# A change to a kernel

A Trainium2 kernel in Tile for eight cores. Each change is traced through the code before it is run; then its result is given, and at the end why.

## The inputs

From the reference program:

~~~python
kernel_name = 'mk_flamingo_gated_d2_seqx_r4_f70459'
~~~

The reference program's inputs, by name, type and shape, before any split over the cores:

~~~text
x: bfloat16 [4, 512, 256]
ctx_768: bfloat16 [4, 64, 192]
g_xattn: bfloat16 [2]
g_ffn: bfloat16 [2]
L0_xattn_Wq: bfloat16 [256, 256]
L0_xattn_bq: bfloat16 [256]
L0_xattn_Wk: bfloat16 [192, 256]
L0_xattn_bk: bfloat16 [256]
L0_xattn_Wv: bfloat16 [192, 256]
L0_xattn_bv: bfloat16 [256]
L0_xattn_Wo: bfloat16 [256, 256]
L0_xattn_bo: bfloat16 [256]
L0_ffn_Wg: bfloat16 [8, 256]
L0_ffn_bg: bfloat16 [8]
L0_ffn_w1: bfloat16 [8, 512, 256]
L0_ffn_w2: bfloat16 [8, 256, 256]
L1_xattn_w_q: bfloat16 [256, 1024]
L1_xattn_w_k: bfloat16 [192, 1024]
L1_xattn_w_v: bfloat16 [192, 1024]
L1_xattn_w_out: bfloat16 [1024, 256]
L1_xattn_b_out: bfloat16 [256]
L1_ffn_Win: bfloat16 [256, 64]
L1_ffn_bin_: bfloat16 [64]
L1_ffn_W1: bfloat16 [64, 16]
L1_ffn_b1: bfloat16 [64, 16]
L1_ffn_W2: bfloat16 [64, 16]
L1_ffn_b2: bfloat16 [64]
L1_ffn_Wout: bfloat16 [64, 256]
L1_ffn_bout: bfloat16 [256]
~~~

## The kernel

This version passes the check below.

~~~python
import concourse.bass as bass
import concourse.tile as tile
from concourse import mybir
from concourse.masks import make_identity
BF = mybir.dt.bfloat16
FH = mybir.dt.float16
F32 = mybir.dt.float32
AF = mybir.ActivationFunctionType
ALU = mybir.AluOpType
AX = mybir.AxisListType
CLAMP = 10000.0
EPS = 1e-5
REDO_ENGINES = (mybir.EngineType.PE, mybir.EngineType.DVE, mybir.EngineType.Activation, mybir.EngineType.Pool)
def input_shard_spec():
    return {
        "x": (("core_a", "core_b"), "hbm", None),
        "ctx_768": (("core_a", "core_b"), None, None),
    }
def kernel(tc: tile.TileContext, ins: dict, outs: list) -> None:
    nc = tc.nc
    out = outs[0]
    with (
        tc.sbuf_pool(name="cst", bufs=1) as cst,
        tc.sbuf_pool(name="wrk", bufs=3) as wrk,
        tc.psum_pool(name="ps", bufs=3) as psp,
        tc.psum_pool(name="pacc", bufs=1) as pacc,
    ):
        def ct(shape, dt=BF, name=None):
            return cst.tile(shape, dt, name=name + ("x" if ex[0] else ""))
        def wt(shape, dt=BF, name=None):
            return wrk.tile(shape, dt, name=f"{name}_{cur[0]}")
        cur = [0]
        ex = [False]
        def ps(dt=F32):
            return psp.tile([128, 512 if dt == F32 else 1024], dt, name="ps", tag=f"ps{cur[0]}")
        def pa():
            return pacc.tile([128, 512], F32, name="acc", tag=f"acc{cur[0]}")
        mm = nc.tensor.matmul
        row = lambda ap: ap.rearrange("(o n) -> o n", o=1)
        x_sb = ct([128, 2, 256], BF, "x_sb")
        nc.sync.dma_start(out=x_sb[:], in_=ins["x"].rearrange("b (t p) d -> p (b t) d", t=2))
        ctx_sb = ct([64, 192], BF, "ctx_sb")
        nc.scalar.dma_start(out=ctx_sb[:], in_=ins["ctx_768"].rearrange("b k c -> (b k) c"))
        wk0 = ct([96, 2, 256], BF, "wk0")
        nc.sync.dma_start(out=wk0[:], in_=ins["L0_xattn_Wk"].rearrange("(k p) n -> p k n", p=96))
        wq0 = ct([128, 2, 256], BF, "wq0")
        nc.sync.dma_start(out=wq0[:], in_=ins["L0_xattn_Wq"].rearrange("(k p) n -> p k n", p=128))
        bqk = ct([128, 2, 2], BF, "bqk")
        nc.scalar.dma_start(out=bqk[:, 1, :], in_=ins["L0_xattn_bk"].rearrange("(k p) -> p k", p=128))
        nc.scalar.dma_start(out=bqk[:, 0, :], in_=ins["L0_xattn_bq"].rearrange("(k p) -> p k", p=128))
        wv0 = ct([96, 2, 256], BF, "wv0")
        nc.sync.dma_start(out=wv0[:], in_=ins["L0_xattn_Wv"].rearrange("(k p) n -> p k n", p=96))
        rows = ct([1, 3, 256], BF, "rows")
        nc.scalar.dma_start(out=rows[:, 0, :], in_=row(ins["L0_xattn_bv"]))
        nc.scalar.dma_start(out=rows[:, 1, :], in_=row(ins["L0_xattn_bo"]))
        wo0 = ct([128, 2, 256], BF, "wo0")
        nc.sync.dma_start(out=wo0[:], in_=ins["L0_xattn_Wo"].rearrange("(k p) n -> p k n", p=128))
        g_sb = ct([128, 4], BF, "g_sb")
        wg = ct([128, 2, 8], BF, "wg")
        bgr = ct([1, 8], BF, "bgr")
        def loads_a():
            nc.gpsimd.dma_start(out=g_sb[:, 0:2], in_=row(ins["g_xattn"]).broadcast_to([128, 2]))
            nc.gpsimd.dma_start(out=g_sb[:, 2:4], in_=row(ins["g_ffn"]).broadcast_to([128, 2]))
            for k in range(2):
                nc.gpsimd.dma_start(out=wg[:, k, :], in_=ins["L0_ffn_Wg"][:, k * 128:(k + 1) * 128].rearrange("e p -> p e"))
            nc.gpsimd.dma_start(out=bgr[:], in_=row(ins["L0_ffn_bg"]))
        w1t = [ct([128, 2, 1024], BF, f"w1t{i}") for i in range(4)]
        w2t = [ct([128, 2, 512], BF, f"w2t{i}") for i in range(4)]
        w1f = ins["L0_ffn_w1"].rearrange("e f d -> (e f) d")
        w2f = ins["L0_ffn_w2"].rearrange("e d f -> (e d) f")
        for i in range(4):
            nc.sync.dma_start_transpose(out=w1t[i][:], in_=w1f[i * 1024:(i + 1) * 1024, :])
            nc.sync.dma_start_transpose(out=w2t[i][:], in_=w2f[i * 512:(i + 1) * 512, :])
        wq1t = ct([128, 8, 256], BF, "wq1t")
        nc.sync.dma_start_transpose(out=wq1t[:], in_=ins["L1_xattn_w_q"][:, :])
        wk1 = ct([96, 2, 1024], BF, "wk1")
        nc.sync.dma_start(out=wk1[:], in_=ins["L1_xattn_w_k"].rearrange("(k p) n -> p k n", p=96))
        wv1 = ct([96, 2, 1024], BF, "wv1")
        nc.sync.dma_start(out=wv1[:], in_=ins["L1_xattn_w_v"].rearrange("(k p) n -> p k n", p=96))
        wo1 = ct([128, 8, 256], BF, "wo1")
        nc.sync.dma_start(out=wo1[:], in_=ins["L1_xattn_w_out"].rearrange("(k p) n -> p k n", p=128))
        win = ct([128, 2, 64], BF, "win")
        nc.sync.dma_start(out=win[:], in_=ins["L1_ffn_Win"].rearrange("(k p) n -> p k n", p=128))
        w1s = ct([64, 16], BF, "w1s")
        e1 = ct([65, 64, 16], BF, "e1")
        nc.sync.dma_start(out=e1[64:65].rearrange("p m i -> p (m i)"), in_=ins["L1_ffn_b1"].rearrange("m i -> (m i)").rearrange("(o n) -> o n", o=1))
        wout = ct([65, 256], BF, "wout")
        nc.sync.dma_start(out=wout[0:64, :], in_=ins["L1_ffn_Wout"][:, :])
        nc.sync.dma_start(out=wout[64:65, :], in_=row(ins["L1_ffn_bout"]))
        cols64 = ct([64, 2], BF, "cols64")
        w2c = ct([128, 8], BF, "w2c")
        def loads_b():
            nc.gpsimd.dma_start(out=w2c[:], in_=ins["L1_ffn_W2"].rearrange("(c m) i -> (m i) c", c=8))
            nc.gpsimd.dma_start(out=w1s[:], in_=ins["L1_ffn_W1"][:, :])
            nc.gpsimd.dma_start(out=rows[:, 2, :], in_=row(ins["L1_xattn_b_out"]))
            nc.gpsimd.dma_start(out=cols64[:, 0:1], in_=ins["L1_ffn_bin_"].rearrange("(p o) -> p o", o=1))
            nc.gpsimd.dma_start(out=cols64[:, 1:2], in_=ins["L1_ffn_b2"].rearrange("(p o) -> p o", o=1))
        ones = ct([128, 128], BF, "ones")
        nc.vector.memset(ones[:], 1.0)
        eps = ct([128, 1], F32, "eps")
        nc.vector.memset(eps[:], EPS)
        ident = ct([128, 128], BF, "ident")
        make_identity(nc, ident[:])
        idh = ct([128, 128], FH, "idh")
        nc.vector.tensor_copy(idh[:], ident[:])
        m16 = ct([128, 8], BF, "m16")
        nc.gpsimd.affine_select(out=m16[:], in_=ones[:, :8], pattern=[[-16, 8]], compare_op=ALU.is_ge, fill=0.0, base=0, channel_multiplier=1)
        nc.gpsimd.affine_select(out=m16[:], in_=m16[:], pattern=[[16, 8]], compare_op=ALU.is_ge, fill=0.0, base=15, channel_multiplier=-1)
        iota8 = ct([128, 8], F32, "iota8")
        nc.gpsimd.iota(iota8[:], pattern=[[1, 8]], base=0, channel_multiplier=0, allow_small_or_imprecise_dtypes=True)
        mhalf = ct([128, 1], F32, "mhalf")
        nc.vector.memset(mhalf[:], -0.5)
        tg = ct([128, 4], F32, "tg")
        rs0 = ct([128, 2, 16, 1], F32, "rs0")
        rs1 = ct([128, 2, 16], BF, "rs1")
        tq = ct([128, 2], F32, "tq")
        blk = ct([128, 2], BF, "blk")
        nc.vector.memset(blk[:], 0.0)
        nc.vector.memset(blk[0:64, 0:1], 1.0)
        nc.vector.memset(blk[64:128, 1:2], 1.0)
        def gates():
            nc.scalar.activation(tg[:], g_sb[:], AF.Tanh)
            nc.vector.tensor_scalar(out=tq[:, 0:1], in0=tg[:, 2:3], scalar1=0.25, scalar2=None, op0=ALU.mult)
            nc.vector.tensor_scalar(out=tq[:, 1:2], in0=tg[:, 2:3], scalar1=-0.25, scalar2=None, op0=ALU.mult)
        def layernorm_T(xin, nm, dt):
            st = wt([128, 6], F32, "st")
            mv = wt([128, 2], F32, "mv")
            nc.vector.bn_stats(out=st[:], in_=xin)
            nc.vector.bn_aggr(out=mv[:], in_=st[:])
            rs = wt([128, 1], F32, "rs")
            nc.gpsimd.tensor_tensor(out=rs[:], in0=mv[:, 1:2], in1=eps[:], op=ALU.add)
            nc.gpsimd.tensor_tensor(out=rs[:], in0=rs[:], in1=mhalf[:], op=ALU.pow)
            y = wt([128, 256], dt, "y" + str(dt))
            yT = ct([128, 2, 128], dt, nm)
            nc.vector.tensor_scalar(out=y[:], in0=xin, scalar1=mv[:, 0:1], scalar2=rs[:], op0=ALU.subtract, op1=ALU.mult)
            p = ps(dt)
            for k in range(2):
                nc.tensor.transpose(p[:, k * 128:(k + 1) * 128], y[:, k * 128:(k + 1) * 128], (idh if dt == FH else ident)[:])
            nc.scalar.copy(yT[:].rearrange("p k t -> p (k t)"), p[:, :256])
            return yT
        ctxT = ct([96, 2, 2, 64], BF, "ctxT")
        p = ps(BF)
        for k in range(2):
            nc.tensor.transpose(p[:96, k * 64:(k + 1) * 64], ctx_sb[:, k * 96:(k + 1) * 96], ident[:64, :64])
        for r in range(2):
            nc.vector.tensor_copy(ctxT[:, :, r, :], p[:96, :128].rearrange("p (k n) -> p k n", k=2))
        k0T = ct([128, 2, 64], F32, "k0T")
        k0bd = ct([128, 2, 8, 64], FH, "k0bd")
        p = ps()
        for m in range(2):
            for k in range(2):
                mm(p[:, m * 64:(m + 1) * 64], lhsT=wk0[:, k, m * 128:(m + 1) * 128], rhs=ctxT[:, k, 0, :], start=k == 0, stop=k == 1)
        for m in range(2):
            nc.vector.tensor_scalar(out=k0T[:, m, :], in0=p[:, m * 64:(m + 1) * 64], scalar1=bqk[:, 1, m:m + 1], scalar2=0.25, op0=ALU.add, op1=ALU.mult)
            nc.vector.tensor_tensor(out=k0bd[:, m], in0=k0T[:, m, :].unsqueeze(1).broadcast_to([128, 8, 64]),
                                    in1=m16[:].unsqueeze(2).broadcast_to([128, 8, 64]), op=ALU.mult)
        v0x = ct([128, 8, 2, 17], FH, "v0x")
        nc.vector.memset(v0x[:], 0.0)
        p = ps()
        mm(p[:, :256], lhsT=ones[0:1, :128], rhs=rows[:, 0, :], start=True, stop=False)
        for k in range(2):
            mm(p[:, :256], lhsT=ctxT[:, k].rearrange("p a b -> p (a b)"), rhs=wv0[:, k, :], start=False, stop=k == 1)
        pv = p[:, :256].rearrange("p (i h d) -> p i h d", i=8, h=2)
        for hh in range(2):
            s = slice(hh * 64, hh * 64 + 64)
            nc.vector.tensor_copy(v0x[s, :, hh, 0:16], pv[s, :, hh, :])
            nc.vector.memset(v0x[s, :, hh, 16:17], 1.0)
        def softmax_rows(pscore, eT, clip):
            p3 = pscore[:].rearrange("p (h k) -> p h k", h=8)
            sc = wt([128, 8, 64], F32, "sc")
            if clip:
                nc.vector.tensor_scalar(out=sc[:], in0=p3, scalar1=CLAMP, scalar2=-CLAMP, op0=ALU.min, op1=ALU.max)
            else:
                nc.vector.tensor_copy(sc[:], p3)
            mx = wt([128, 8, 1], F32, "mx")
            nc.vector.tensor_reduce(out=mx[:], in_=sc[:], axis=AX.X, op=ALU.max)
            nc.vector.tensor_tensor(out=sc[:], in0=sc[:], in1=mx[:].broadcast_to([128, 8, 64]), op=ALU.subtract)
            nc.scalar.activation(sc[:], sc[:], AF.Exp)
            sm = wt([128, 8, 1], F32, "sm")
            nc.vector.tensor_reduce(out=sm[:], in_=sc[:], axis=AX.X, op=ALU.add)
            nc.vector.reciprocal(out=sm[:], in_=sm[:])
            pn = wt([128, 8, 64], BF, "pn")
            nc.vector.tensor_tensor(out=pn[:], in0=sc[:], in1=sm[:].broadcast_to([128, 8, 64]), op=ALU.mult)
            pt = ps(BF)
            for c in range(4):
                nc.tensor.transpose(pt[:, c * 128:(c + 1) * 128], pn[:, 2 * c:2 * c + 2, :].rearrange("p h k -> p (h k)"), ident[:])
            nc.vector.tensor_copy(eT, pt[:, :512])
        X1, X2, X3, ZT = {}, {}, {}, {}
        def l0(t):
            xin = x_sb[:, t, :]
            yT = layernorm_T(xin, f"y0T{t}", FH)
            qT = ct([128, 2, 128], FH, f"q0T{t}")
            p = ps()
            for m in range(2):
                for k in range(2):
                    mm(p[:, m * 128:(m + 1) * 128], lhsT=wq0[:, k, m * 128:(m + 1) * 128], rhs=yT[:, k, :], start=k == 0, stop=k == 1)
            for m in range(2):
                nc.scalar.activation(qT[:, m, :], p[:, m * 128:(m + 1) * 128], AF.Identity, bias=bqk[:, 0, m:m + 1])
            eT = ct([128, 8, 128], BF, f"e0T{t}")
            po = pa()
            for hf in range(2):
                p = ps()
                ej = eT[:, hf * 4:(hf + 1) * 4, :].rearrange("p c t -> p (c t)")
                if ex[0]:
                    mm(p[:], lhsT=qT[:, hf, :], rhs=k0bd[:, hf].rearrange("p h k -> p (h k)"), start=True, stop=True)
                    softmax_rows(p, ej, True)
                else:
                    for c in range(4):
                        mm(p[:, c * 128:(c + 1) * 128], lhsT=k0bd[:, hf, 2 * c:2 * c + 2, :].rearrange("p h k -> p (h k)"), rhs=qT[:, hf, :], start=True, stop=True)
                    nc.scalar.activation(ej, p[:], AF.Exp)
                for c in range(4):
                    i = hf * 4 + c
                    mm(po[:, i * 34:(i + 1) * 34], lhsT=eT[:, i, :], rhs=v0x[:, i].rearrange("p h d -> p (h d)"), start=True, stop=True)
            p17 = po[:, :272].rearrange("p (h d) -> p h d", d=17)
            rc = rs0[:, t]
            nc.vector.reciprocal(out=rc, in_=p17[:, :, 16:17])
            o = wt([128, 16, 16], FH, "o")
            nc.vector.tensor_tensor(out=o[:], in0=p17[:, :, 0:16], in1=rc.broadcast_to([128, 16, 16]), op=ALU.mult)
            pt = ps(FH)
            for k in range(2):
                nc.tensor.transpose(pt[:, k * 128:(k + 1) * 128], o[:, k * 8:(k + 1) * 8, :].rearrange("p h d -> p (h d)"), idh[:])
            oT = wt([128, 2, 128], FH, "oT")
            nc.scalar.copy(oT[:].rearrange("p k t -> p (k t)"), pt[:, :256])
            p = ps()
            mm(p[:, :256], lhsT=ones[0:1, :128], rhs=rows[:, 1, :], start=True, stop=False)
            for k in range(2):
                mm(p[:, :256], lhsT=oT[:, k, :], rhs=wo0[:, k, :], start=False, stop=k == 1)
            X1[t] = ct([128, 256], F32, f"x1{t}")
            nc.vector.scalar_tensor_tensor(out=X1[t][:], in0=p[:, :256], scalar=tg[:, 0:1], in1=xin, op0=ALU.mult, op1=ALU.add)
        CB = {}
        def router(t):
            zT = ZT[t] = layernorm_T(X1[t][:], f"zT{t}", FH)
            lg = ps()
            mm(lg[:, :8], lhsT=ones[0:1, :128], rhs=bgr[:], start=True, stop=False)
            for k in range(2):
                mm(lg[:, :8], lhsT=zT[:, k, :], rhs=wg[:, k, :], start=False, stop=k == 1)
            mx8 = wt([128, 8], F32, "mx8")
            nc.vector.max(out=mx8[:], in_=lg[:, :8])
            ix8 = wt([128, 8], mybir.dt.uint32, "ix8")
            nc.vector.max_index(out=ix8[:], in_max=mx8[:], in_values=lg[:, :8])
            fx = wt([128, 2], F32, "fx")
            nc.vector.tensor_copy(fx[:], ix8[:, 0:2])
            dl = wt([128, 1], F32, "dl")
            nc.vector.tensor_tensor(out=dl[:], in0=mx8[:, 0:1], in1=mx8[:, 1:2], op=ALU.subtract)
            th = wt([128, 1], F32, "thr")
            nc.scalar.activation(th[:], dl[:], AF.Tanh, scale=0.5)
            w01 = wt([128, 2], F32, "w01")
            nc.vector.tensor_scalar(out=w01[:, 0:1], in0=th[:], scalar1=tq[:, 0:1], scalar2=tq[:, 0:1], op0=ALU.mult, op1=ALU.add)
            nc.vector.tensor_scalar(out=w01[:, 1:2], in0=th[:], scalar1=tq[:, 1:2], scalar2=tq[:, 0:1], op0=ALU.mult, op1=ALU.add)
            c0 = wt([128, 2, 8], F32, "c0")
            for j in range(2):
                nc.vector.tensor_scalar(out=c0[:, j, :], in0=iota8[:], scalar1=fx[:, j:j + 1], scalar2=w01[:, j:j + 1], op0=ALU.is_equal, op1=ALU.mult)
            cmb = wt([128, 8], BF, "cmb")
            nc.vector.tensor_tensor(out=cmb[:], in0=c0[:, 0, :], in1=c0[:, 1, :], op=ALU.add)
            cb = CB[t] = ct([128, 8, 128], BF, f"cb{t}")
            for j in range(2):
                p = ps()
                for u in range(4):
                    e = 4 * j + u
                    mm(p[:, u * 128:(u + 1) * 128], lhsT=cmb[:, e:e + 1].broadcast_to([128, 128]), rhs=ident[:], start=True, stop=True)
                nc.scalar.copy(cb[:, 4 * j:4 * j + 4, :].rearrange("p u t -> p (u t)"), p[:])
        def moe(t):
            acc = pa()
            zT, cb = ZT[t], CB[t]
            for e in range(8):
                p = ps()
                for c in range(4):
                    for k in range(2):
                        col = (e % 2) * 512 + c * 128
                        mm(p[:, c * 128:(c + 1) * 128], lhsT=w1t[e // 2][:, k, col:col + 128], rhs=zT[:, k, :], start=k == 0, stop=k == 1)
                th = wt([128, 256], F32, "th")
                nc.scalar.activation(th[:], p[:, 0:256], AF.Tanh, scale=0.5)
                u = wt([128, 2, 128], BF, "u")
                nc.scalar.copy(u[:].rearrange("p c t -> p (c t)"), p[:, 256:512])
                nc.gpsimd.tensor_tensor(out=u[:], in0=u[:], in1=cb[:, e, :].unsqueeze(1).broadcast_to([128, 2, 128]), op=ALU.mult)
                s = wt([128, 256], BF, "s")
                nc.vector.scalar_tensor_tensor(out=s[:], in0=th[:], scalar=1.0, in1=p[:, 0:256], op0=ALU.add, op1=ALU.mult)
                a = wt([128, 256], BF, "a")
                nc.vector.tensor_tensor(out=a[:], in0=s[:], in1=u[:].rearrange("p c t -> p (c t)"), op=ALU.mult)
                for c in range(2):
                    mm(acc[:, :256], lhsT=a[:, c * 128:(c + 1) * 128], rhs=w2t[e // 2][:, c, (e % 2) * 256:(e % 2 + 1) * 256],
                       start=(e == 0 and c == 0), stop=(e == 7 and c == 1))
            X2[t] = ct([128, 256], F32, f"x2{t}")
            nc.vector.tensor_tensor(out=X2[t][:], in0=acc[:, :256], in1=X1[t][:], op=ALU.add)
        a1 = ct([128, 2, 1024], BF, "a1")
        vw1 = ct([128, 8, 256], BF, "vw1")
        w2bd = ct([128, 8, 64], BF, "w2bd")
        def pre1():
            k1bd = ct([128, 8, 2, 64], BF, "k1bd")
            v1bd = ct([128, 8, 2, 64], BF, "v1bd")
            for (bd, w, sc_) in ((k1bd, wk1, 0.125), (v1bd, wv1, 1.0)):
                nc.gpsimd.memset(bd[:], 0.0)
                p = ps()
                for i in range(8):
                    for k in range(2):
                        mm(p[:, i * 64:(i + 1) * 64], lhsT=w[:, k, i * 128:(i + 1) * 128], rhs=ctxT[:, k, 0, :], start=k == 0, stop=k == 1)
                p3 = p[:].rearrange("p (i n) -> p i n", i=8)
                for hh in range(2):
                    s = slice(hh * 64, hh * 64 + 64)
                    nc.scalar.activation(bd[s, :, hh, :], p3[s], AF.Copy, scale=sc_)
            for c in range(2):
                for h2 in range(2):
                    p = ps()
                    for i in range(4):
                        ii = h2 * 4 + i
                        mm(p[:, i * 128:(i + 1) * 128], lhsT=wq1t[:, ii, c * 128:(c + 1) * 128], rhs=k1bd[:, ii].rearrange("p h k -> p (h k)"), start=True, stop=True)
                    nc.vector.tensor_copy(a1[:, c, h2 * 512:(h2 + 1) * 512], p[:])
            for j in range(4):
                p = ps()
                for u in range(2):
                    i = 2 * j + u
                    mm(p[:, u * 256:(u + 1) * 256], lhsT=v1bd[:, i].rearrange("p h k -> p (h k)"), rhs=wo1[:, i, :], start=True, stop=True)
                nc.scalar.copy(vw1[:, 2 * j:2 * j + 2, :].rearrange("p u t -> p (u t)"), p[:])
            nc.gpsimd.affine_select(out=e1[:64], in_=w1s[:].unsqueeze(1).broadcast_to([64, 64, 16]), pattern=[[-1, 64], [0, 16]],
                                    compare_op=ALU.is_equal, fill=0.0, base=0, channel_multiplier=1)
            nc.gpsimd.affine_select(out=w2bd[:], in_=w2c[:].unsqueeze(2).broadcast_to([128, 8, 64]), pattern=[[128, 8], [-16, 64]],
                                    compare_op=ALU.is_ge, fill=0.0, base=0, channel_multiplier=1)
            nc.gpsimd.affine_select(out=w2bd[:], in_=w2bd[:], pattern=[[-128, 8], [16, 64]],
                                    compare_op=ALU.is_ge, fill=0.0, base=15, channel_multiplier=-1)
        def l1(t):
            yT = layernorm_T(X2[t][:], f"y1T{t}", BF)
            pT = ct([128, 8, 128], BF, f"p1T{t}")
            if ex[0]:
                for hf in range(2):
                    p = ps()
                    for k in range(2):
                        mm(p[:], lhsT=yT[:, k, :], rhs=a1[:, k, hf * 512:(hf + 1) * 512], start=k == 0, stop=k == 1)
                    softmax_rows(p, pT[:, hf * 4:(hf + 1) * 4, :].rearrange("p c t -> p (c t)"), False)
            else:
                eT = ct([128, 8, 128], BF, f"e1T{t}")
                psm = pa()
                for hf in range(2):
                    p = ps()
                    for c in range(4):
                        i = hf * 4 + c
                        for k in range(2):
                            mm(p[:, c * 128:(c + 1) * 128], lhsT=a1[:, k, i * 128:(i + 1) * 128], rhs=yT[:, k, :], start=k == 0, stop=k == 1)
                    nc.scalar.activation(eT[:, hf * 4:(hf + 1) * 4, :].rearrange("p c t -> p (c t)"), p[:], AF.Exp)
                    for c in range(4):
                        i = hf * 4 + c
                        mm(psm[:, 2 * i:2 * i + 2], lhsT=eT[:, i, :], rhs=blk[:], start=True, stop=True)
                with nc.allow_low_precision("softmax normaliser used as a matmul operand"):
                    nc.vector.reciprocal(out=rs1[:, t], in_=psm[:, :16])
                rcb = wt([128, 16, 64], BF, "rcb")
                nc.vector.tensor_copy(rcb[:], rs1[:, t].unsqueeze(2).broadcast_to([128, 16, 64]))
                for hf in range(2):
                    p = ps()
                    for c in range(4):
                        i = hf * 4 + c
                        mm(p[:, c * 128:(c + 1) * 128], lhsT=rcb[:, 2 * i:2 * i + 2, :].rearrange("p h k -> p (h k)"), rhs=ident[:], start=True, stop=True)
                    sl = slice(hf * 4, (hf + 1) * 4)
                    nc.vector.tensor_tensor(out=pT[:, sl, :].rearrange("p c t -> p (c t)"), in0=p[:], in1=eT[:, sl, :].rearrange("p c t -> p (c t)"), op=ALU.mult)
            acc = pa()
            mm(acc[:, :256], lhsT=ones[0:1, :128], rhs=rows[:, 2, :], start=True, stop=False)
            for i in range(8):
                mm(acc[:, :256], lhsT=pT[:, i, :], rhs=vw1[:, i, :], start=False, stop=i == 7)
            X3[t] = ct([128, 256], F32, f"x3{t}")
            nc.vector.scalar_tensor_tensor(out=X3[t][:], in0=acc[:, :256], scalar=tg[:, 1:2], in1=X2[t][:], op0=ALU.mult, op1=ALU.add)
        MINE = {t: ct([128, 256], BF, f"mine{t}") for t in range(2)}
        def ffn(t):
            wT = layernorm_T(X3[t][:], f"w3T{t}", BF)
            sT = wt([65, 128], BF, "sT")
            nc.gpsimd.memset(sT[64:65, :], 1.0)
            p = ps()
            for k in range(2):
                mm(p[:64, :128], lhsT=win[:, k, :], rhs=wT[:, k, :], start=k == 0, stop=k == 1)
            nc.scalar.activation(sT[:64, :], p[:64, :128], AF.Identity, bias=cols64[:, 0:1])
            hT = wt([128, 8, 128], BF, "hT")
            pg = pa()
            for j in range(2):
                p = ps()
                for u in range(4):
                    c = 4 * j + u
                    mm(p[:, u * 128:(u + 1) * 128], lhsT=e1[:, c * 8:(c + 1) * 8, :].rearrange("p m i -> p (m i)"), rhs=sT[:], start=True, stop=True)
                hj = hT[:, 4 * j:4 * j + 4, :].rearrange("p c t -> p (c t)")
                if j == 0:
                    nc.scalar.activation(hj, p[:], AF.Relu)
                else:
                    nc.vector.tensor_scalar(out=hj, in0=p[:], scalar1=0.0, scalar2=None, op0=ALU.max)
                for u in range(4):
                    c = 4 * j + u
                    mm(pg[:64, :128], lhsT=w2bd[:, c, :], rhs=hT[:, c, :], start=c == 0, stop=c == 7)
            gT = wt([65, 128], BF, "gT")
            nc.gpsimd.memset(gT[64:65, :], 1.0)
            nc.scalar.activation(gT[:64, :], pg[:64, :128], AF.Identity, bias=cols64[:, 1:2])
            p = ps()
            mm(p[:, :256], lhsT=gT[:], rhs=wout[:], start=True, stop=True)
            nc.vector.scalar_tensor_tensor(out=MINE[t][:], in0=p[:, :256], scalar=tg[:, 3:4], in1=X3[t][:], op0=ALU.mult, op1=ALU.add)
        def run(fn, t):
            cur[0] = t
            fn(t)
        loads_a()
        gates()
        run(l0, 0)
        run(l0, 1)
        run(router, 0)
        run(moe, 0)
        loads_b()
        run(router, 1)
        pre1()
        run(l1, 0)
        run(ffn, 0)
        run(moe, 1)
        run(l1, 1)
        run(ffn, 1)
        ck = ct([128, 64], F32, "ck")
        cb_ = ct([128, 64], BF, "ckb")
        for (v, o) in ((rs0[:].rearrange("p t h o -> p (t h o)"), 0), (rs1[:].rearrange("p t h -> p (t h)"), 32)):
            nc.gpsimd.tensor_scalar(out=ck[:, o:o + 32], in0=v, scalar1=1e15, scalar2=1e-30, op0=ALU.min, op1=ALU.max)
            nc.vector.tensor_tensor(out=cb_[:, o:o + 32], in0=ck[:, o:o + 32], in1=v, op=ALU.not_equal)
        p = ps()
        mm(p[0:1, :64], lhsT=ones[:, 0:1], rhs=cb_[:], start=True, stop=True)
        bad = ct([1, 1], mybir.dt.int32, "bad")
        LAST = nc.vector.tensor_reduce(out=bad[:], in_=p[0:1, :64], axis=AX.X, op=ALU.max)
        isbad = nc.values_load(bad[:], engines=REDO_ENGINES, min_val=0, max_val=128)
        with tc.If(isbad > 0, preferred_fallthrough_block=False, name="redo"):
            ex[0] = True
            for t in range(2):
                for fn in (l0, router, moe, l1, ffn):
                    run(fn, t)
            ex[0] = False
        every = [ct([128, 8, 256], BF, f"every{t}") for t in range(2)]
        of = out.rearrange("b s d -> (b s d)").rearrange("(r t p f) -> t p r f", r=8, t=2, p=128)
        tc.hold_ready_signals([list(range(8))], LAST.ins)
        with tc.collective(replica_groups=[list(range(8))], shared_outs=[every[0][:], every[1][:]], sems=2) as cc:
            sems = cc.sems
            for t in range(2):
                cc.remote_dma_broadcast_einops(every[t][:], MINE[t][:], remote_sem=sems[t], repeat="R p f -> S p R f")
            for t in range(2):
                cc.wait_inc(sems[t], 16, acquire=[every[t][:]])
        for t in range(2):
            nc.sync.dma_start(out=of[t], in_=every[t][:])
~~~

## The check

Each version is built for the chip and then run in the instruction-level simulator with its race detector on. The run must end, and the outputs must be finite and agree with the reference within bounds. A version can fail by a data race, a semaphore race, a deadlock, NaN or inf, wrong values, a read of memory that it has not written, or a refusal by the build. The simulator fills memory that was never written with NaN and refuses most reads of bytes that still belong to an earlier tile. Tile gives a tile its slot at its first write; tiles of one tag take their slots in the order in which the code first writes them, while other ready work may be reordered; a deadlock over slots is found when the kernel is built.

## Change 1, to the kernel above

~~~diff
--- before.py
+++ after.py
@@ -51,19 +51,16 @@
         wv0 = ct([96, 2, 256], BF, "wv0")
         nc.sync.dma_start(out=wv0[:], in_=ins["L0_xattn_Wv"].rearrange("(k p) n -> p k n", p=96))
         rows = ct([1, 3, 256], BF, "rows")
-        nc.scalar.dma_start(out=rows[:, 0, :], in_=row(ins["L0_xattn_bv"]))
-        nc.scalar.dma_start(out=rows[:, 1, :], in_=row(ins["L0_xattn_bo"]))
         wo0 = ct([128, 2, 256], BF, "wo0")
         nc.sync.dma_start(out=wo0[:], in_=ins["L0_xattn_Wo"].rearrange("(k p) n -> p k n", p=128))
         g_sb = ct([128, 4], BF, "g_sb")
         wg = ct([128, 2, 8], BF, "wg")
         bgr = ct([1, 8], BF, "bgr")
         def loads_a():
+            nc.gpsimd.dma_start(out=rows[:, 0, :], in_=row(ins["L0_xattn_bv"]))
+            nc.gpsimd.dma_start(out=rows[:, 1, :], in_=row(ins["L0_xattn_bo"]))
             nc.gpsimd.dma_start(out=g_sb[:, 0:2], in_=row(ins["g_xattn"]).broadcast_to([128, 2]))
             nc.gpsimd.dma_start(out=g_sb[:, 2:4], in_=row(ins["g_ffn"]).broadcast_to([128, 2]))
-            for k in range(2):
-                nc.gpsimd.dma_start(out=wg[:, k, :], in_=ins["L0_ffn_Wg"][:, k * 128:(k + 1) * 128].rearrange("e p -> p e"))
-            nc.gpsimd.dma_start(out=bgr[:], in_=row(ins["L0_ffn_bg"]))
         w1t = [ct([128, 2, 1024], BF, f"w1t{i}") for i in range(4)]
         w2t = [ct([128, 2, 512], BF, f"w2t{i}") for i in range(4)]
         w1f = ins["L0_ffn_w1"].rearrange("e f d -> (e f) d")
@@ -71,6 +68,10 @@
         for i in range(4):
             nc.sync.dma_start_transpose(out=w1t[i][:], in_=w1f[i * 1024:(i + 1) * 1024, :])
             nc.sync.dma_start_transpose(out=w2t[i][:], in_=w2f[i * 512:(i + 1) * 512, :])
+            if i == 0:
+                for k in range(2):
+                    nc.sync.dma_start(out=wg[:, k, :], in_=ins["L0_ffn_Wg"][:, k * 128:(k + 1) * 128].rearrange("e p -> p e"))
+                nc.sync.dma_start(out=bgr[:], in_=row(ins["L0_ffn_bg"]))
         wq1t = ct([128, 8, 256], BF, "wq1t")
         nc.sync.dma_start_transpose(out=wq1t[:], in_=ins["L1_xattn_w_q"][:, :])
         wk1 = ct([96, 2, 1024], BF, "wk1")
@@ -97,23 +98,23 @@
             nc.gpsimd.dma_start(out=cols64[:, 1:2], in_=ins["L1_ffn_b2"].rearrange("(p o) -> p o", o=1))
         ones = ct([128, 128], BF, "ones")
         nc.vector.memset(ones[:], 1.0)
-        eps = ct([128, 1], F32, "eps")
-        nc.vector.memset(eps[:], EPS)
+        mhalf = ct([128, 1], F32, "mhalf")
+        nc.vector.memset(mhalf[:], -0.5)
+        warm = ct([1, 1], F32, "warm")
+        nc.scalar.activation(warm[:], ones[0:1, 0:1], AF.Tanh)
         ident = ct([128, 128], BF, "ident")
         make_identity(nc, ident[:])
         idh = ct([128, 128], FH, "idh")
         nc.vector.tensor_copy(idh[:], ident[:])
-        m16 = ct([128, 8], BF, "m16")
+        m16 = ct([128, 8], FH, "m16")
         nc.gpsimd.affine_select(out=m16[:], in_=ones[:, :8], pattern=[[-16, 8]], compare_op=ALU.is_ge, fill=0.0, base=0, channel_multiplier=1)
         nc.gpsimd.affine_select(out=m16[:], in_=m16[:], pattern=[[16, 8]], compare_op=ALU.is_ge, fill=0.0, base=15, channel_multiplier=-1)
-        iota8 = ct([128, 8], F32, "iota8")
-        nc.gpsimd.iota(iota8[:], pattern=[[1, 8]], base=0, channel_multiplier=0, allow_small_or_imprecise_dtypes=True)
-        mhalf = ct([128, 1], F32, "mhalf")
-        nc.vector.memset(mhalf[:], -0.5)
+        iota8 = ct([128, 2, 8], F32, "iota8")
+        nc.gpsimd.iota(iota8[:], pattern=[[0, 2], [1, 8]], base=0, channel_multiplier=0, allow_small_or_imprecise_dtypes=True)
         tg = ct([128, 4], F32, "tg")
         rs0 = ct([128, 2, 16, 1], F32, "rs0")
         rs1 = ct([128, 2, 16], BF, "rs1")
-        tq = ct([128, 2], F32, "tq")
+        tq = ct([128, 1], F32, "tq")
         blk = ct([128, 2], BF, "blk")
         nc.vector.memset(blk[:], 0.0)
         nc.vector.memset(blk[0:64, 0:1], 1.0)
@@ -121,14 +122,13 @@
         def gates():
             nc.scalar.activation(tg[:], g_sb[:], AF.Tanh)
             nc.vector.tensor_scalar(out=tq[:, 0:1], in0=tg[:, 2:3], scalar1=0.25, scalar2=None, op0=ALU.mult)
-            nc.vector.tensor_scalar(out=tq[:, 1:2], in0=tg[:, 2:3], scalar1=-0.25, scalar2=None, op0=ALU.mult)
         def layernorm_T(xin, nm, dt):
             st = wt([128, 6], F32, "st")
             mv = wt([128, 2], F32, "mv")
             nc.vector.bn_stats(out=st[:], in_=xin)
             nc.vector.bn_aggr(out=mv[:], in_=st[:])
             rs = wt([128, 1], F32, "rs")
-            nc.gpsimd.tensor_tensor(out=rs[:], in0=mv[:, 1:2], in1=eps[:], op=ALU.add)
+            nc.vector.tensor_scalar(out=rs[:], in0=mv[:, 1:2], scalar1=EPS, scalar2=None, op0=ALU.add)
             nc.gpsimd.tensor_tensor(out=rs[:], in0=rs[:], in1=mhalf[:], op=ALU.pow)
             y = wt([128, 256], dt, "y" + str(dt))
             yT = ct([128, 2, 128], dt, nm)
@@ -138,13 +138,14 @@
                 nc.tensor.transpose(p[:, k * 128:(k + 1) * 128], y[:, k * 128:(k + 1) * 128], (idh if dt == FH else ident)[:])
             nc.scalar.copy(yT[:].rearrange("p k t -> p (k t)"), p[:, :256])
             return yT
+        loads_a()
         ctxT = ct([96, 2, 2, 64], BF, "ctxT")
         p = ps(BF)
         for k in range(2):
             nc.tensor.transpose(p[:96, k * 64:(k + 1) * 64], ctx_sb[:, k * 96:(k + 1) * 96], ident[:64, :64])
         for r in range(2):
             nc.vector.tensor_copy(ctxT[:, :, r, :], p[:96, :128].rearrange("p (k n) -> p k n", k=2))
-        k0T = ct([128, 2, 64], F32, "k0T")
+        k0T = ct([128, 2, 64], FH, "k0T")
         k0bd = ct([128, 2, 8, 64], FH, "k0bd")
         p = ps()
         for m in range(2):
@@ -238,36 +239,43 @@
             nc.vector.max(out=mx8[:], in_=lg[:, :8])
             ix8 = wt([128, 8], mybir.dt.uint32, "ix8")
             nc.vector.max_index(out=ix8[:], in_max=mx8[:], in_values=lg[:, :8])
-            fx = wt([128, 2], F32, "fx")
-            nc.vector.tensor_copy(fx[:], ix8[:, 0:2])
             dl = wt([128, 1], F32, "dl")
             nc.vector.tensor_tensor(out=dl[:], in0=mx8[:, 0:1], in1=mx8[:, 1:2], op=ALU.subtract)
             th = wt([128, 1], F32, "thr")
             nc.scalar.activation(th[:], dl[:], AF.Tanh, scale=0.5)
-            w01 = wt([128, 2], F32, "w01")
-            nc.vector.tensor_scalar(out=w01[:, 0:1], in0=th[:], scalar1=tq[:, 0:1], scalar2=tq[:, 0:1], op0=ALU.mult, op1=ALU.add)
-            nc.vector.tensor_scalar(out=w01[:, 1:2], in0=th[:], scalar1=tq[:, 1:2], scalar2=tq[:, 0:1], op0=ALU.mult, op1=ALU.add)
-            c0 = wt([128, 2, 8], F32, "c0")
-            for j in range(2):
-                nc.vector.tensor_scalar(out=c0[:, j, :], in0=iota8[:], scalar1=fx[:, j:j + 1], scalar2=w01[:, j:j + 1], op0=ALU.is_equal, op1=ALU.mult)
-            cmb = wt([128, 8], BF, "cmb")
-            nc.vector.tensor_tensor(out=cmb[:], in0=c0[:, 0, :], in1=c0[:, 1, :], op=ALU.add)
+            fx = wt([128, 2], F32, "fx")
+            nc.vector.tensor_copy(fx[:], ix8[:, 0:2])
+            oh = wt([128, 2, 8], F32, "oh")
+            nc.vector.tensor_tensor(out=oh[:], in0=iota8[:], in1=fx[:].unsqueeze(2).broadcast_to([128, 2, 8]), op=ALU.is_equal)
+            us = wt([128, 2, 8], F32, "us")
+            nc.vector.tensor_tensor(out=us[:, 0, :], in0=oh[:, 0, :], in1=oh[:, 1, :], op=ALU.subtract)
+            nc.vector.tensor_tensor(out=us[:, 1, :], in0=oh[:, 0, :], in1=oh[:, 1, :], op=ALU.add)
+            cmb = CMB[t] = ct([128, 8], BF, f"cmb{t}")
+            nc.vector.scalar_tensor_tensor(out=cmb[:], in0=us[:, 0, :], scalar=th[:], in1=us[:, 1, :], op0=ALU.mult, op1=ALU.add)
+        CMB = {}
+        def combine(t):
             cb = CB[t] = ct([128, 8, 128], BF, f"cb{t}")
             for j in range(2):
                 p = ps()
                 for u in range(4):
                     e = 4 * j + u
-                    mm(p[:, u * 128:(u + 1) * 128], lhsT=cmb[:, e:e + 1].broadcast_to([128, 128]), rhs=ident[:], start=True, stop=True)
+                    mm(p[:, u * 128:(u + 1) * 128], lhsT=CMB[t][:, e:e + 1].broadcast_to([128, 128]), rhs=ident[:], start=True, stop=True)
                 nc.scalar.copy(cb[:, 4 * j:4 * j + 4, :].rearrange("p u t -> p (u t)"), p[:])
         def moe(t):
             acc = pa()
-            zT, cb = ZT[t], CB[t]
-            for e in range(8):
+            zT = ZT[t]
+            def up(e):
                 p = ps()
                 for c in range(4):
                     for k in range(2):
                         col = (e % 2) * 512 + c * 128
                         mm(p[:, c * 128:(c + 1) * 128], lhsT=w1t[e // 2][:, k, col:col + 128], rhs=zT[:, k, :], start=k == 0, stop=k == 1)
+                return p
+            ahead = {0: up(0)}
+            combine(t)
+            cb = CB[t]
+            for e in range(8):
+                p = ahead.pop(e) if e in ahead else up(e)
                 th = wt([128, 256], F32, "th")
                 nc.scalar.activation(th[:], p[:, 0:256], AF.Tanh, scale=0.5)
                 u = wt([128, 2, 128], BF, "u")
@@ -281,7 +289,7 @@
                     mm(acc[:, :256], lhsT=a[:, c * 128:(c + 1) * 128], rhs=w2t[e // 2][:, c, (e % 2) * 256:(e % 2 + 1) * 256],
                        start=(e == 0 and c == 0), stop=(e == 7 and c == 1))
             X2[t] = ct([128, 256], F32, f"x2{t}")
-            nc.vector.tensor_tensor(out=X2[t][:], in0=acc[:, :256], in1=X1[t][:], op=ALU.add)
+            nc.vector.scalar_tensor_tensor(out=X2[t][:], in0=acc[:, :256], scalar=tq[:], in1=X1[t][:], op0=ALU.mult, op1=ALU.add)
         a1 = ct([128, 2, 1024], BF, "a1")
         vw1 = ct([128, 8, 256], BF, "vw1")
         w2bd = ct([128, 8, 64], BF, "w2bd")
@@ -329,27 +337,31 @@
             else:
                 eT = ct([128, 8, 128], BF, f"e1T{t}")
                 psm = pa()
-                for hf in range(2):
+                def scores(hf):
                     p = ps()
+                    sl = slice(hf * 4, (hf + 1) * 4)
                     for c in range(4):
                         i = hf * 4 + c
                         for k in range(2):
                             mm(p[:, c * 128:(c + 1) * 128], lhsT=a1[:, k, i * 128:(i + 1) * 128], rhs=yT[:, k, :], start=k == 0, stop=k == 1)
-                    nc.scalar.activation(eT[:, hf * 4:(hf + 1) * 4, :].rearrange("p c t -> p (c t)"), p[:], AF.Exp)
-                    for c in range(4):
-                        i = hf * 4 + c
+                    nc.scalar.activation(eT[:, sl, :].rearrange("p c t -> p (c t)"), p[:], AF.Exp)
+                def normalise(hf):
+                    sl = slice(hf * 4, (hf + 1) * 4)
+                    hs = slice(hf * 8, hf * 8 + 8)
+                    for i in range(hf * 4, hf * 4 + 4):
                         mm(psm[:, 2 * i:2 * i + 2], lhsT=eT[:, i, :], rhs=blk[:], start=True, stop=True)
-                with nc.allow_low_precision("softmax normaliser used as a matmul operand"):
-                    nc.vector.reciprocal(out=rs1[:, t], in_=psm[:, :16])
-                rcb = wt([128, 16, 64], BF, "rcb")
-                nc.vector.tensor_copy(rcb[:], rs1[:, t].unsqueeze(2).broadcast_to([128, 16, 64]))
-                for hf in range(2):
+                    with nc.allow_low_precision("softmax normaliser used as a matmul operand"):
+                        nc.vector.reciprocal(out=rs1[:, t, hs], in_=psm[:, hs])
+                    rcb = wt([128, 8, 64], BF, "rcb")
+                    nc.vector.tensor_copy(rcb[:], rs1[:, t, hs].unsqueeze(2).broadcast_to([128, 8, 64]))
                     p = ps()
                     for c in range(4):
-                        i = hf * 4 + c
-                        mm(p[:, c * 128:(c + 1) * 128], lhsT=rcb[:, 2 * i:2 * i + 2, :].rearrange("p h k -> p (h k)"), rhs=ident[:], start=True, stop=True)
-                    sl = slice(hf * 4, (hf + 1) * 4)
+                        mm(p[:, c * 128:(c + 1) * 128], lhsT=rcb[:, 2 * c:2 * c + 2, :].rearrange("p h k -> p (h k)"), rhs=ident[:], start=True, stop=True)
                     nc.vector.tensor_tensor(out=pT[:, sl, :].rearrange("p c t -> p (c t)"), in0=p[:], in1=eT[:, sl, :].rearrange("p c t -> p (c t)"), op=ALU.mult)
+                scores(0)
+                scores(1)
+                normalise(0)
+                normalise(1)
             acc = pa()
             mm(acc[:, :256], lhsT=ones[0:1, :128], rhs=rows[:, 2, :], start=True, stop=False)
             for i in range(8):
@@ -389,7 +401,6 @@
         def run(fn, t):
             cur[0] = t
             fn(t)
-        loads_a()
         gates()
         run(l0, 0)
         run(l0, 1)
@@ -397,16 +408,16 @@
         run(moe, 0)
         loads_b()
         run(router, 1)
+        run(moe, 1)
         pre1()
         run(l1, 0)
+        run(l1, 1)
         run(ffn, 0)
-        run(moe, 1)
-        run(l1, 1)
         run(ffn, 1)
         ck = ct([128, 64], F32, "ck")
         cb_ = ct([128, 64], BF, "ckb")
         for (v, o) in ((rs0[:].rearrange("p t h o -> p (t h o)"), 0), (rs1[:].rearrange("p t h -> p (t h)"), 32)):
-            nc.gpsimd.tensor_scalar(out=ck[:, o:o + 32], in0=v, scalar1=1e15, scalar2=1e-30, op0=ALU.min, op1=ALU.max)
+            nc.vector.tensor_scalar(out=ck[:, o:o + 32], in0=v, scalar1=1e15, scalar2=1e-30, op0=ALU.min, op1=ALU.max)
             nc.vector.tensor_tensor(out=cb_[:, o:o + 32], in0=ck[:, o:o + 32], in1=v, op=ALU.not_equal)
         p = ps()
         mm(p[0:1, :64], lhsT=ones[:, 0:1], rhs=cb_[:], start=True, stop=True)
~~~

### Trace

1. The diff in order.
 - The `rows` loads 0 and 1 go from the scalar queue into `loads_a` on gpsimd. The `wg` and `bgr` loads go to sync, after the first transpose pair.
 - `eps` is removed, `mhalf` moves earlier, `warm` [1,1] is new. `m16` and `k0T` become FH, `iota8` becomes [128,2,8], `tq` becomes [128,1].
 - The epsilon add moves to vector. `loads_a()` is called before `ctxT`.
 - The router computes `oh`, `us` and an unscaled `cmb` kept in `CMB`. `combine(t)` is split out and called in `moe` after `up(0)` (tags ps0/ps1). `X2` gets the scale `tq`.
 - `l1` splits into `scores` and `normalise`; `rcb` halves to [128,8,64].
 - `moe(1)` runs before `pre1`, `l1(1)` before `ffn(0)`. The `ck` clamp moves to vector.

2. Are `rows` written before the reads? `rows[:, 0, :]` is first read by the `v0x` bias matmul, and `rows[:, 1, :]` in `l0`. The call `loads_a()` stands just above `ctxT`, ahead of both, so the read-after-write dependency is tracked and a semaphore is generated. `g_sb` is read by `gates()`, also later. `rows[:, 2, :]` is still written in `loads_b()`, before `l1`.

3. Is the `wg` load legal on sync? It fills [128,8] from a source with partition step 1 and inner step 256, hence 2-byte runs: 128·8 = 1024 descriptors over 16 engines, 64 each plus the completion, far below the 65,535 limit that the Trainium skill's DMA page gives for a HWDGE engine. There is no cast. The existing `bqk` load on the scalar queue has the same form, with inner step 128. It sits between DMA transposes; the same page restricts two transposing streams, and says a transpose next to ordinary DMAs needs nothing. All transposes remain on sync. The writes precede `router`, the first reader.

4. Constants. Any leftover `eps` read? Its only reader was the replaced gpsimd add; the new line uses the immediate `EPS`. `mhalf` is memset before `layernorm_T` uses it. `warm` reads `ones[0:1, 0:1]`, memset two statements earlier; nobody reads `warm`, so its value does not reach the outputs. `ct` receives shape, dtype and name in order, and `ex` exists by then.

5. `m16` in FH: the first `affine_select` reads bf16 `ones` and writes fp16, a cast that the earlier lines did not have. Values are 0 and 1, exact in both. No printed line or rule stands against a dtype change on that GpSimd operation in SBUF; the Trainium skill does not say either way. It remains a small build risk. `k0T` now rounds to fp16 at the tensor_scalar; before, the rounding happened when `k0bd` was written, after multiplying by 0 or 1. The result is the same number.

6. Router arithmetic. The old weights were tq·(1+th) and tq·(1−th), with tq = 0.25·tg[2]. New: `us[:,0]` = oh0−oh1 and `us[:,1]` = oh0+oh1, so `cmb` = (oh0−oh1)·th + oh0+oh1 = oh0(1+th)+oh1(1−th). The factor 0.25·tg then appears in `scalar=tq[:]` of `X2`, since acc is linear in `cmb`. The old `tq[:, 1:2]` has no remaining reader. Bias terms are not part of acc. bf16 rounding stays relative, so the scale shift does not worsen it.

7. Shapes. `iota8` with pattern [[0,2],[1,8]] holds 0..7 twice. `fx[:].unsqueeze(2).broadcast_to([128, 2, 8])` gives index j along the middle axis: oh[:,0,e] = (e == fx0). In `cmb`, `th[:]` is [128,1] F32 and both inputs are [128,8] SBUF starting at partition 0. For `X2`, only `acc` is in PSUM, so the one-PSUM-input limit holds.

8. PSUM slots in `moe`. Tags ps0 and ps1 have 3 slots each (6 banks), acc0 and acc1 one each: 8 banks in all, unchanged. For t=0: `up(0)` takes a slot, `combine` two more, each freed by `nc.scalar.copy`. `e=0` pops `ahead[0]`; its readers are the Tanh, the copy to `u`, and the `s` operation, none of which needs another ps slot. `up(1)` can take a slot freed by a combine copy. At e=7 the same: at most three live. Does `u` need `cb` before `combine` ends? `cb` depends only on `CMB` and `ident`, so no cycle. `CMB = {}` executes before any `router` call.

9. `l1` slots. For t=0: `layernorm_T` one ps tile, freed by its copy; `scores(0)` and `scores(1)` two, each freed by its Exp; `normalise(0)` and `normalise(1)` one each, freed by the multiply. No reader of an earlier tile waits on a later one. `psm` and `acc` share a one-slot tag: `acc` is first written by the `rows[:, 2, :]` matmul, after `normalise(1)`, and `psm` is released by the second reciprocal, which does not need `acc`.

10. Does `normalise(1)` touch `psm` while the first half is being read? hf=0 writes columns 0–7 (i=0..3, 2i..2i+1) and reads `psm[:, 0:8]`; hf=1 writes and reads 8–15. Same bank: a PE write beside a vector read would collide on hardware, but Tile serialises any same-bank pair of two engines within a tensor. Each matmul is `start=True, stop=True`; clearing written bits leaves data, so the earlier columns keep their values. `rs1[:, t, hs]` covers 16 columns over both calls, so the final check sees every element written.

11. `rcb` in `normalise`: local c = 0..3 covers heads 2c, 2c+1 of the half, matching i = hf·4+c and `eT[:, sl, :]`. `rs1[:, t, hs].unsqueeze(2)` broadcasts to [128,8,64]. At hf=1, c=3 it takes local heads 6, 7, global 14, 15. The numbers match the former indexing.

12. Reordering. `pre1` runs with `cur` = 1 as before, now after `moe(1)` in ps1; `moe(1)` needs nothing from `pre1`, so tag order makes no cycle. `l1(0)` needs `a1` and `vw1`, both written in `pre1`. `ffn(0)` needs `X3[0]` from `l1(0)`. `MINE[0]` and `MINE[1]` still precede the collective. acc1 is used in the order l0, moe, l1, ffn.

13. The redo block runs `l0, router, moe, l1, ffn` per t; `router` sets `CMB[t]` under an "x" name before `moe` calls `combine`. Its `l1` takes the `ex[0]` branch, without the new functions. The clamp on vector reads `rs0` and `rs1` in SBUF; a finite in-range value passes unchanged, so `not_equal` gives zero, and inf is clipped and flagged.

14. Weighing. No fault follows from a printed line. The riskiest new access is `psm`, read between two groups of matmuls into its bank, closed by bank serialisation and the disjoint column slice `hs`. A lesser doubt is the bf16-to-fp16 `affine_select`. The forecast is a pass.

Verdict before the run: it passes the check (chance of passing: 90 in 100).

### Result

The version passed the check.

## Why change 1 passed

A near version read memory that it had not written, or went out of bounds:

~~~text
concourse.bass_interp.WorkerFailure: Worker process crashed during simulation: 1 (exit code 1), 2 (exit code 1), 3 (exit code 1), 4 (exit code 1), 5 (exit code 1), 6 (exit code 1), 7 (exit code 1), 8 (exit code 1)
Worker 1 raised RuntimeError: Attempt to read data for sbuf tensor rows_119 (id: 12) accessed memory that's uninitialized
(The other workers' errors are in this exception's `raised`, and on stderr.)
~~~

From that version to this one:

~~~diff
--- before.py
+++ after.py
@@ -139,4 +139,5 @@
             nc.scalar.copy(yT[:].rearrange("p k t -> p (k t)"), p[:, :256])
             return yT
+        loads_a()
         ctxT = ct([96, 2, 2, 64], BF, "ctxT")
         p = ps(BF)
@@ -401,5 +402,4 @@
             cur[0] = t
             fn(t)
-        loads_a()
         gates()
         run(l0, 0)
~~~

The place most easily broken is the move of the `rows` loads. Change 1 deletes the two scalar-queue loads that stood near the top and puts `nc.gpsimd.dma_start(out=rows[:, 0, :], ...)` and the load of `rows[:, 1, :]` inside `loads_a`. Defining that function traces nothing; only the call does. The first reader is the `v0x` bias matmul, `mm(p[:, :256], lhsT=ones[0:1, :128], rhs=rows[:, 0, :], start=True, stop=False)`, which is traced before `gates()` and `l0`.

The line that keeps it right is the call `loads_a()` directly above `ctxT`. The write is then traced before the read, and Tile generates the wait between them.

The near version differs only in that call: it stands just before `gates()`, after the `v0x` matmul. There the matmul has no earlier writer of `rows[:, 0, :]` to depend on, and the run ended with "sbuf tensor rows_119 (id: 12) accessed memory that's uninitialized". The message names the tensor, not the reader; the code leaves only the `v0x` matmul, since `rows[:, 1, :]` is read only in `l0`, after the late call, and `rows[:, 2, :]` only in `l1`, after `loads_b()`.

The deciding rule comes from the message together with the order of the code: bytes of a tile that a matmul such as this one reads must have a writer earlier in traced order than their first reader. In the earlier kernel the late call was harmless because the scalar-queue loads had already filled both rows.

The trace in hindsight. The forecast was right, and step 2 decided it: it names the `v0x` bias matmul as first reader and `loads_a()` above `ctxT` as the writer. The weighing in step 14 named `psm` as the riskiest access instead of this one.

Step 4 says that `ones` was memset "two statements earlier" than the `warm` activation; that holds only if instructions are counted, since it stands four statements above, and the order it relies on is right. 

Step 5 left the bf16-to-fp16 `affine_select` open; the pass settles that the build and simulator accept it, nothing about the chip.

To carry over. When loads move into a helper function, find where the helper is called, not where it is defined, and check that the call precedes the first reader of every buffer it fills.
